# A change to a kernel

A Trainium2 kernel in Tile for eight cores. Each change is traced through the code before it is run; then its result is given, and at the end why.

## The reference

~~~python
import numpy as np
import jax
import jax.numpy as jnp
def _softmax(x, axis=-1):
    return jax.nn.softmax(x, axis=axis)
def _gelu(x):
    return jax.nn.gelu(x, approximate=True)
def _silu(x):
    return jax.nn.silu(x)
def _sigmoid(x):
    return jax.nn.sigmoid(x)
def _layernorm(x, axis=-1, eps=1e-05):
    m = jnp.mean(x, axis=axis, keepdims=True)
    v = jnp.var(x, axis=axis, keepdims=True)
    return (x - m) / jnp.sqrt(v + eps)
def _scatter_add(tgt, idx, src, axis=0):
    return tgt.at[idx].add(src)
def _segment_sum(src, seg, n):
    return jax.ops.segment_sum(src, seg, n)
kernel_name = 'mk_xattn_seq_d1_seqx_r4_17b4b7'
def setup_float32(seed: int=0):
    np.random.seed(seed)
    _w = jnp.asarray
    def _rec_inputs():
        import jax
        import jax.numpy as jnp
        _rk = jax.random.key(0)
        x = -0.000719 + 1.001 * jax.random.normal(jax.random.fold_in(_rk, 1), (8, 512, 320), jnp.float32)
        _lenS = 512 - jax.random.randint(jax.random.fold_in(_rk, 7), (8,), 0, max(1, 512 // 4) + 1, jnp.int32)
        _lenS2 = 512 - jax.random.randint(jax.random.fold_in(_rk, 8), (8,), 0, max(1, 512 // 4) + 1, jnp.int32)
        _ctx_2048P = jax.random.normal(jax.random.fold_in(_rk, 11), (8, 16, 512), jnp.float32)
        _ctx_2048c = jax.random.dirichlet(jax.random.fold_in(_rk, 511), 0.3 * jnp.ones((16,), jnp.float32), (8, 512))
        _ctx_2048t = jnp.einsum('bsk,bkd->bsd', _ctx_2048c, _ctx_2048P)
        _ctx_2048t = _ctx_2048t * jax.lax.rsqrt(jnp.mean(jnp.square(_ctx_2048t)) + 1e-12) * 0.953939
        ctx_2048 = 0.00257118 + 0.99863 * (_ctx_2048t + 0.3 * jax.random.normal(jax.random.fold_in(_rk, 611), (8, 512, 512), jnp.float32))
        fside_S_0 = jax.random.uniform(jax.random.fold_in(_rk, 12), (512,), jnp.float32, 0.0, 0.999706)
        return (x, ctx_2048, fside_S_0)
    x, ctx_2048, fside_S_0 = _rec_inputs()
    def _L0_xattn_setup():
        import jax, jax.numpy as jnp
        import numpy as np
        HEADS = 20
        NUM_TOKENS = 4
        IP_SCALE = 1.0
        SEM_SCALE = 0.5
        RESCALE = 1.0
        EPS = 1e-12
        def _l2norm(x, axis=-1):
            n = jnp.sqrt(jnp.sum(x * x, axis=axis, keepdims=True))
            return x / jnp.maximum(n, EPS)
        key = jax.random.key(0)
        ks = jax.random.split(key, 10)
        B, S, C = (2, 256, 320)
        T, E = (81, 512)
        inp = {'hidden_states': jax.random.normal(ks[0], (B, S, C), jnp.float32), 'encoder_hidden_states': jax.random.normal(ks[1], (B, T, E), jnp.float32), 'spatial_mask': jax.random.uniform(ks[2], (S,), jnp.float32), 'W_q': jax.random.normal(ks[3], (C, C), jnp.float32) * C ** (-0.5), 'W_k': jax.random.normal(ks[4], (E, C), jnp.float32) * E ** (-0.5), 'W_v': jax.random.normal(ks[5], (E, C), jnp.float32) * E ** (-0.5), 'W_k_ip': jax.random.normal(ks[6], (E, C), jnp.float32) * E ** (-0.5), 'W_v_ip': jax.random.normal(ks[7], (E, C), jnp.float32) * E ** (-0.5), 'W_out': jax.random.normal(ks[8], (C, C), jnp.float32) * C ** (-0.5), 'b_out': jnp.zeros((C,), jnp.float32)}
        return inp
    _L0_xattn_all = _L0_xattn_setup()
    _L0_xattn_in = {k: v for k, v in _L0_xattn_all.items() if k in ('W_q', 'W_k', 'W_v', 'W_k_ip', 'W_v_ip', 'W_out', 'b_out')}
    del _L0_xattn_all
    return {'x': x, 'ctx_2048': ctx_2048, 'fside_S_0': fside_S_0, 'L0_xattn_W_q': _L0_xattn_in['W_q'], 'L0_xattn_W_k': _L0_xattn_in['W_k'], 'L0_xattn_W_v': _L0_xattn_in['W_v'], 'L0_xattn_W_k_ip': _L0_xattn_in['W_k_ip'], 'L0_xattn_W_v_ip': _L0_xattn_in['W_v_ip'], 'L0_xattn_W_out': _L0_xattn_in['W_out'], 'L0_xattn_b_out': _L0_xattn_in['b_out']}
def reference_float32(x, ctx_2048, fside_S_0, L0_xattn_W_q, L0_xattn_W_k, L0_xattn_W_v, L0_xattn_W_k_ip, L0_xattn_W_v_ip, L0_xattn_W_out, L0_xattn_b_out):
    import jax
    import jax.numpy as jnp
    def _L0_xattn_ref(hidden_states, encoder_hidden_states, spatial_mask, W_q, W_k, W_v, W_k_ip, W_v_ip, W_out, b_out):
        import jax, jax.numpy as jnp
        import numpy as np
        HEADS = 20
        NUM_TOKENS = 4
        IP_SCALE = 1.0
        SEM_SCALE = 0.5
        RESCALE = 1.0
        EPS = 1e-12
        def _l2norm(x, axis=-1):
            n = jnp.sqrt(jnp.sum(x * x, axis=axis, keepdims=True))
            return x / jnp.maximum(n, EPS)
        B, S, C = hidden_states.shape
        H = HEADS
        Dh = C // H
        attn_scale = Dh ** (-0.5)
        residual = hidden_states
        text_ehs = encoder_hidden_states[:, :-NUM_TOKENS]
        ip_ehs = encoder_hidden_states[:, -NUM_TOKENS:]
        def heads(x):
            return x.reshape(B, -1, H, Dh).transpose(0, 2, 1, 3)
        q = heads(hidden_states @ W_q)
        k_t = heads(text_ehs @ W_k)
        v_t = heads(text_ehs @ W_v)
        scores_t = jnp.einsum('bhsd,bhtd->bhst', q, k_t) * attn_scale
        probs_t = jax.nn.softmax(scores_t, axis=-1)
        text_out = jnp.einsum('bhst,bhtd->bhsd', probs_t, v_t)
        text_out = text_out.transpose(0, 2, 1, 3).reshape(B, S, C)
        k_ip = heads(ip_ehs @ W_k_ip)
        v_ip = heads(ip_ehs @ W_v_ip)
        attn_scores = jnp.einsum('bhsd,bhnd->bhsn', q, k_ip) * attn_scale
        qsem = jnp.einsum('bhst,bte->bhse', probs_t, text_ehs)
        qsem = _l2norm(qsem)
        ip_n = _l2norm(ip_ehs)
        sem = jnp.einsum('bhse,bne->bhsn', qsem, ip_n)
        sem = jax.lax.stop_gradient(sem)
        fused = attn_scores + SEM_SCALE * sem
        probs_ip = jax.nn.softmax(fused, axis=-1)
        probs_ip = probs_ip * spatial_mask[None, None, :, None]
        ip_out = jnp.einsum('bhsn,bhnd->bhsd', probs_ip, v_ip)
        ip_out = ip_out.transpose(0, 2, 1, 3).reshape(B, S, C)
        out = text_out + IP_SCALE * ip_out
        out = out @ W_out + b_out
        out = out + residual
        return out / RESCALE
    x = _L0_xattn_ref(x, ctx_2048, fside_S_0, L0_xattn_W_q, L0_xattn_W_k, L0_xattn_W_v, L0_xattn_W_k_ip, L0_xattn_W_v_ip, L0_xattn_W_out, L0_xattn_b_out)
    return x
_drawn_inputs = setup_float32
def setup_float32(seed=0):
    import zlib
    import numpy as np
    out = dict(_drawn_inputs(seed))
    spreads = {'L0_xattn_b_out': (0.0, 0.1)}
    factors = {}
    for name, (base, spread) in spreads.items():
        noise = np.random.default_rng([zlib.crc32(name.encode()), seed]).standard_normal(out[name].shape)
        drawn = base * np.exp(spread * noise) if base else spread * noise
        out[name] = jnp.asarray(drawn.astype(out[name].dtype))
    for name, factor in factors.items():
        out[name] = (out[name] * factor).astype(out[name].dtype)
    return out
def setup_inputs():
    return {k: jnp.asarray(v).astype(jnp.bfloat16) for k, v in setup_float32(0).items()}
def reference(**inputs):
    out = reference_float32(**{k: v.astype(jnp.float32) for k, v in inputs.items()})
    return jax.tree.map(lambda v: v.astype(jnp.bfloat16), out)
~~~

## The kernel

This version passes the check below.

~~~python
import numpy as np
import ml_dtypes
import concourse.bass as bass
from concourse import mybir
from contextlib import ExitStack
F32 = mybir.dt.float32
BF = mybir.dt.bfloat16
I32 = mybir.dt.int32
ACT = mybir.ActivationFunctionType
ALU = mybir.AluOpType
AX = mybir.AxisListType
ENG = mybir.EngineType
HEADS = [0, 2, 4, 6, 1, 3, 5, 7, 8, 10, 12, 14, 9, 11, 13, 15, 16, 18, 17, 19]
BLK = [0, 0, 1, 1, 2]
TK = [128, 128, 128, 124]
NU = 20
GUARD_STEP = 7
BOUND2 = 120.0 ** 2
def input_shard_spec():
    return {
        "x": (("core_a", "core_b", "hbm"), None, None),
        "ctx_2048": (("core_a", "core_b", "hbm"), None, None),
    }
def _const():
    ident = np.eye(128, dtype=np.float32)
    ind = np.zeros((128, 32), np.float32)
    mq = np.zeros((128, 3, 20), np.float32)
    mv = np.zeros((128, 3, 20), np.float32)
    par = np.zeros((128, 5), np.float32)
    one = np.zeros((128, 5), np.float32)
    for p in range(128):
        ind[p, p // 32] = 1.0
        for blk in range(3):
            c = blk * 128 + (p if blk < 2 else p % 64)
            mq[p, blk, c // 16] = 1
            if blk < 2 or p < 64:
                mv[p, blk, c // 16] = 1
        g, odd = p // 32, (p // 16) % 2
        for quad in range(5):
            want = quad % 2 if quad < 4 else (0 if g < 2 else 1)
            par[p, quad] = 1.0 if odd == want else 0.0
            one[p, quad] = 1.0 if (odd != want and p % 16 == 0) else 0.0
    f = np.concatenate([mq.reshape(128, 60), mv.reshape(128, 60), par, one], 1)
    b = np.concatenate([ident, ind], 1)
    return b.astype(ml_dtypes.bfloat16), f.astype(np.float32)
def kernel(tc, ins, outs):
    nc = tc.nc
    with ExitStack() as st:
        _body(tc, nc, ins, outs[0], st)
def _body(tc, nc, ins, out, st):
    x, ctx, fs = ins["x"], ins["ctx_2048"], ins["fside_S_0"]
    Wq, Wk, Wv = ins["L0_xattn_W_q"], ins["L0_xattn_W_k"], ins["L0_xattn_W_v"]
    Wki, Wvi = ins["L0_xattn_W_k_ip"], ins["L0_xattn_W_v_ip"]
    Wo, bo = ins["L0_xattn_W_out"], ins["L0_xattn_b_out"]
    b_np, f_np = _const()
    b_d = nc.inline_tensor(b_np, name="c_ident")
    f_d = nc.inline_tensor(f_np, name="c_masks")
    PS = bass.MemoryType.PSUM
    pe, dve, act, pool = nc.tensor, nc.vector, nc.scalar, nc.gpsimd
    cst = st.enter_context(tc.tile_pool(name="cst", bufs=1))
    wk = st.enter_context(tc.tile_pool(name="wk", bufs=3))
    fw = st.enter_context(tc.tile_pool(name="fw", bufs=2))
    def ct(shape, dt, name):
        return cst.tile(shape, dt, name=name)
    ctx_sb = ct([128, 4, 512], BF, "ctx_sb")
    x_sb = ct([128, 4, 384], BF, "x_sb")
    wq_sb = ct([128, 3, 384], BF, "wq_sb")
    wk_sb = ct([128, 4, 384], BF, "wk_sb")
    wvg_sb = ct([128, 4, 324], BF, "wvg_sb")
    wki_sb = ct([128, 4, 384], BF, "wki_sb")
    wvi_sb = ct([128, 4, 384], BF, "wvi_sb")
    wf_sb = ct([128, 4, 320], BF, "wf_sb")
    fs_sb = ct([128, 4], BF, "fs_sb")
    cb = ct([128, 160], BF, "cb")
    fm = ct([128, 130], F32, "fm")
    ident, ind = cb[:, 0:128], cb[:, 128:160]
    ctxT = ct([128, 4, 512], BF, "ctxT")
    xT = ct([128, 3, 512], BF, "xT")
    qM = ct([128, 5, 512], BF, "qM")
    kM = ct([128, 5, 512], BF, "kM")
    sq = ct([128, 2, 5, 512], BF, "sq")
    M = ct([128, 4, 512], BF, "M")
    VG = ct([128, 4, 20, 32], BF, "VG")
    E21 = ct([128, 32], BF, "E21")
    ones = ct([128, 128], BF, "ones")
    warm = ct([128, 512], BF, "warm")
    kbd = ct([128, 3, 20, 4], BF, "kbd")
    vbd = ct([128, 3, 20, 4], BF, "vbd")
    ipsq = ct([128, 4, 4], BF, "ipsq")
    ipr = ct([128, 4], F32, "ipr")
    fs32 = ct([128, 4], F32, "fs32")
    gm = ct([128, 8], F32, "gm")
    okb = ct([128, 2], BF, "okb")
    cnt = ct([1, 4], F32, "cnt")
    flag = ct([1, 1], I32, "flag")
    Fs = [ct([128, 512], BF, "F%d" % i) for i in range(2)]
    def r4(w):
        return w.rearrange("(k p) c -> p k c", p=128)
    sy, sc_ = nc.sync, nc.scalar
    sc_.dma_start(cb[:], b_d[:, :])
    sy.dma_start(ctx_sb[:, 0, :], ctx[0, 0:128, :])
    sc_.dma_start(ctx_sb[:, 1, :], ctx[0, 128:256, :])
    sy.dma_start(ctx_sb[:, 2, :], ctx[0, 256:384, :])
    sc_.dma_start(ctx_sb[:, 3, :], ctx[0, 384:512, :])
    pool.dma_start(fm[:], f_d[:, :])
    sy.dma_start(wk_sb[:, :, 0:320], r4(Wk[:, :]))
    sc_.dma_start(x_sb[:, :, 0:320], r4(x[0]))
    sy.dma_start(wq_sb[:, 0:2, 0:320], r4(Wq[0:256, :]))
    sc_.dma_start(wq_sb[0:64, 2, 0:320], Wq[256:320, :])
    sy.dma_start(wvg_sb[:, :, 0:320], r4(Wv[:, :]))
    dve.memset(warm[:], 0.0)
    pool.memset(x_sb[:, :, 320:384], 0.0)
    pool.memset(wq_sb[64:128, 2, 0:320], 0.0)
    pool.memset(ones[:], 1.0)
    pool.memset(E21[:], 0.0)
    pool.memset(E21[:, 21:22], 1.0)
    pool.memset(VG[:], 0.0)
    pool.memset(VG[:, :, :, 16:17], 1.0)
    pool.memset(wf_sb[:, 2:4, :], 0.0)
    for F in Fs:
        pool.memset(F[:, 320:512], 0.0)
        pool.memset(F[:, 464:465], 1.0)
    sy.dma_start(wki_sb[:, :, 0:320], r4(Wki[:, :]))
    sy.dma_start(wvi_sb[:, :, 0:320], r4(Wvi[:, :]))
    sy.dma_start(wf_sb[:, 0:2, :], r4(Wo[0:256, :]))
    sy.dma_start(wf_sb[0:64, 2, :], Wo[256:320, :])
    sy.dma_start(wf_sb[80:81, 3, :], bo[:].rearrange("(o c) -> o c", o=1))
    sy.dma_start(fs_sb[:], fs[:].rearrange("(k p) -> p k", p=128))
    for w in (wk_sb, wq_sb, wki_sb, wvi_sb):
        pool.tensor_copy(w[:, :, 320:384], w[:, :, 256:320])
    act.preload_act_table_set("natural_log_exp_and_others")
    yp = st.enter_context(tc.tile_pool(name="yp", bufs=3, space=PS))
    op = st.enter_context(tc.tile_pool(name="op", bufs=1, space=PS))
    evs = [0]
    def evac(o, i):
        evs[0] += 1
        (dve.tensor_copy if evs[0] % 2 else act.copy)(o, i)
    def kq(blk, tk, tq):
        def lhs(w, kc):
            return w[:, kc, blk * 128:(blk + 1) * 128]
        quads = [q for q in range(5) if BLK[q] == blk]
        for kc in range(4):
            pe.matmul(tk[:], lhs(wk_sb, kc), ctxT[:, kc, :], start=kc == 0, stop=kc == 3)
        for i, q in enumerate(quads):
            p, o = fm[:, 120 + q:121 + q], fm[:, 125 + q:126 + q]
            if i == 0:
                dve.tensor_scalar(kM[:, q, :], tk[:], p, o, ALU.mult, ALU.add)
            else:
                act.activation(kM[:, q, :], tk[:], ACT.Identity, bias=o, scale=p)
        for kc in range(3):
            pe.matmul(tq[:], lhs(wq_sb, kc), xT[:, kc, :], start=kc == 0, stop=kc == 2)
        for i, q in enumerate(quads):
            p = fm[:, 120 + q:121 + q]
            if i == 0:
                dve.tensor_scalar(qM[:, q, :], tq[:], p, None, ALU.mult)
            else:
                act.mul(qM[:, q, :], tq[:], p)
        for q in quads:
            pool.tensor_tensor(sq[:, 0, q, :], kM[:, q, :], kM[:, q, :], ALU.mult)
            pool.tensor_tensor(sq[:, 1, q, :], qM[:, q, :], qM[:, q, :], ALU.mult)
    def ytile(shape, dt=F32):
        return yp.tile(shape, dt, name="y", tag="y")
    def gram(j):
        n = 128 * (j + 1)
        t = ytile([128, 512])
        for ec in range(4):
            pe.matmul(t[:, :n], ctxT[:, ec, j * 128:(j + 1) * 128], ctxT[:, ec, 0:n], start=ec == 0, stop=ec == 3)
        dve.tensor_copy(M[:, j, n - 128:n], t[:, n - 128:n])
        if j:
            act.mul(M[:, j, 0:n - 128], t[:, 0:n - 128], 2.0)
    def ipnorm():
        pool.tensor_tensor(ipsq[:], ctxT[:, :, 508:512], ctxT[:, :, 508:512], ALU.mult)
        pool.tensor_copy(wvg_sb[:, :, 320:324], ctxT[:, :, 508:512])
        t = ytile([128, 4])
        for ec in range(4):
            pe.matmul(t[:], ones[:], ipsq[:, ec, :], start=ec == 0, stop=ec == 3)
        dve.tensor_scalar(ipr[:], t[:], 1e-24, float(2.0 ** 20), ALU.max, ALU.mult)
        act.activation(ipr[:], ipr[:], ACT.Ln)
        act.activation(ipr[:], ipr[:], ACT.Exp, scale=-0.5)
        dve.tensor_scalar(ipr[:], ipr[:], 1024.0, None, ALU.mult)
    def vg(tb):
        t = ytile([128, 324])
        for ec in range(4):
            pe.matmul(t[:], ctxT[:, ec, tb * 128:(tb + 1) * 128], wvg_sb[:, ec, :], start=ec == 0, stop=ec == 3)
        act.copy(VG[:, tb, :, 0:16], t[:, 0:320].rearrange("p (h d) -> p h d", h=20))
        dve.tensor_tensor(VG[:, tb, :, 17:21], t[:, 320:324].unsqueeze(1).broadcast_to([128, 20, 4]),
                          ipr[:].unsqueeze(1).broadcast_to([128, 20, 4]), ALU.mult)
    def ipw():
        dve.tensor_copy(fs32[:], fs_sb[:])
        for (w, bd, off) in ((wki_sb, kbd, 0), (wvi_sb, vbd, 60)):
            t = ytile([128, 3, 4])
            for blk in range(3):
                for ec in range(4):
                    pe.matmul(t[:, blk, :], w[:, ec, blk * 128:blk * 128 + 128], ctxT[:, ec, 508:512], start=ec == 0, stop=ec == 3)
            for blk in range(3):
                dve.tensor_tensor(
                    bd[:, blk, :, :],
                    fm[:, off + blk * 20:off + blk * 20 + 20].unsqueeze(2).broadcast_to([128, 20, 4]),
                    t[:, blk, :].unsqueeze(1).broadcast_to([128, 20, 4]), ALU.mult)
        t = ytile([128, 320])
        for kc in range(3):
            pe.matmul(t[0:80, :], vbd[:, kc, :, :].rearrange("p u n -> p (u n)"), wf_sb[:, kc, :], start=kc == 0, stop=kc == 2)
        act.copy(wf_sb[0:80, 3, :], t[0:80, :])
    P, Z, R, O = {}, {}, {}, {}
    def scores(u, pt=None):
        sb, quad = divmod(u, 5)
        S = sp.tile([128, 4, 512], F32, name="S", tag="S")
        for tb in range(4):
            for g in range(4):
                pe.matmul(S[:, g, tb * 128:(tb + 1) * 128],
                          kM[32 * g:32 * g + 32, quad, tb * 128:(tb + 1) * 128],
                          qM[32 * g:32 * g + 32, quad, sb * 128:(sb + 1) * 128],
                          start=True, stop=True, tile_position=(32 * g, 0))
        if pt is None:
            pt = wk.tile([128, 4, 4, 128], BF, name="P", tag="P")
        P[u] = pt
        for hf in range(2):
            act.activation(pt[:, 2 * hf:2 * hf + 2, :, :].rearrange("p g t s -> p g (t s)"),
                           S[:, 2 * hf:2 * hf + 2, :], ACT.Exp, scale=0.25)
    def Y(u, i):
        y = ytile([128, 512])
        m = TK[i]
        for j in range(i, 4):
            k = TK[j]
            pe.matmul(y[:m, :].rearrange("p (g s) -> p g s", g=4), M[:k, j, i * 128:i * 128 + m], P[u][:k, :, j, :],
                      start=j == i, stop=j == 3)
        dve.tensor_tensor(Z[u][:m, i, :].rearrange("p (g s) -> p g s", g=4),
                          y[:m, :].rearrange("p (g s) -> p g s", g=4), P[u][:m, :, i, :], ALU.mult)
    def ztile(u):
        Z[u] = wk.tile([128, 4, 512], BF, name="Z", tag="Z")
    def outp(u):
        sb, quad = divmod(u, 5)
        o = op.tile([128, 128], F32, name="O", tag="O")
        for j in range(4):
            k = TK[j]
            for g in range(4):
                pe.matmul(o[32 * g:32 * g + 32, :], VG[:k, j, HEADS[quad * 4 + g], :], P[u][:k, g, j, :],
                          start=j == 0, stop=False, tile_position=(0, 32 * g))
        for j in range(4):
            k = TK[j]
            for g in range(4):
                pe.matmul(o[32 * g:32 * g + 32, :], E21[:k, :], Z[u][:k, j, g * 128:(g + 1) * 128],
                          start=False, stop=j == 3, tile_position=(0, 32 * g))
        if sb not in R:
            R[sb] = fw.tile([128, 5, 128], BF, name="R", tag="R")
        act.copy(R[sb][:, quad, :], o[:])
    fin = {}
    def fin0(sb):
        d = fin[sb] = {}
        t = ytile([128, 20, 32], BF)
        for quad in range(5):
            if quad < 4:
                b, a = divmod(quad, 2)
                dst = t[:, b * 8:b * 8 + 8, :].rearrange("p (g a) r -> p a g r", a=2)[:, a]
            else:
                dst = t[:, 16:20, :].rearrange("p (g a) r -> p a g r", a=2)
            pe.transpose(dst, R[sb][:, quad, :], ident)
        T = d["T"] = fw.tile([128, 20, 32], BF, name="Tt", tag="Tt")
        act.copy(T[:], t[:])
        i = ytile([128, 80])
        for quad in range(5):
            pe.matmul(i[:], qM[:, quad, sb * 128:(sb + 1) * 128], kbd[:, BLK[quad], :, :].rearrange("p u n -> p (u n)"),
                      start=quad == 0, stop=quad == 4)
        ips = d["ips"] = fw.tile([128, 80], F32, name="ips", tag="ips")
        act.copy(ips[:], i[:])
    def fin1(sb):
        d = fin[sb]
        T, F = d["T"], Fs[sb % 2]
        sc = d["sc"] = fw.tile([128, 8, 20], F32, name="sc", tag="sc")
        rden, n2, L, r, w = [sc[:, i, :] for i in range(5)]
        dve.reciprocal(rden, T[:, :, 16])
        dve.tensor_tensor(n2, T[:, :, 21], rden, ALU.mult)
        dve.tensor_tensor(n2, n2, rden, ALU.mult)
        dve.tensor_scalar(n2, n2, 1e-24, float(2.0 ** 20), ALU.max, ALU.mult)
        act.activation(L, n2, ACT.Ln)
        act.activation(r, L, ACT.Exp, scale=-0.5)
        dve.tensor_tensor(F[:, 0:320].rearrange("p (u d) -> p u d", u=20), T[:, :, 0:16],
                          rden.unsqueeze(2).broadcast_to([128, 20, 16]), ALU.mult)
    def fin2(sb):
        d = fin[sb]
        T, ips, sc = d["T"], d["ips"], d["sc"]
        big = d["big"] = fw.tile([128, 3, 20, 4], F32, name="big", tag="big")
        rden, n2, L, r, w, mx, sm, rs = [sc[:, i, :] for i in range(8)]
        sem, f1, ee = big[:, 0], big[:, 1], big[:, 2]
        fl = "p u n -> p (u n)"
        dve.tensor_tensor(w, r, rden, ALU.mult)
        dve.tensor_tensor(sem, T[:, :, 17:21], w.unsqueeze(2).broadcast_to([128, 20, 4]), ALU.mult)
        dve.tensor_scalar(sem, sem, float(2.0 ** -10), float(-2.0 ** -10), ALU.min, ALU.max)
        dve.scalar_tensor_tensor(f1.rearrange(fl), sem.rearrange(fl), 2048.0, ips[:], ALU.mult, ALU.add)
        dve.tensor_reduce(mx, f1, AX.X, ALU.max)
        dve.tensor_tensor(f1, f1, mx.unsqueeze(2).broadcast_to([128, 20, 4]), ALU.subtract)
        act.activation(ee, f1, ACT.Exp, scale=0.25)
    def fin3(sb):
        d = fin[sb]
        sc, ee, F = d["sc"], d["big"][:, 2], Fs[sb % 2]
        sm, rs = sc[:, 6, :], sc[:, 7, :]
        dve.tensor_reduce(sm, ee, AX.X, ALU.add)
        dve.reciprocal(rs, sm)
        dve.tensor_scalar(rs, rs, fs32[:, sb:sb + 1], None, ALU.mult)
        dve.tensor_tensor(F[:, 384:464].rearrange("p (u n) -> p u n", u=20), ee,
                          rs.unsqueeze(2).broadcast_to([128, 20, 4]), ALU.mult)
    def fin4(sb):
        d = fin[sb]
        F = Fs[sb % 2]
        t = ytile([128, 4, 128], BF)
        for i in range(4):
            pe.transpose(t[:, i, :], F[:, i * 128:(i + 1) * 128], ident)
        FT = d["FT"] = fw.tile([128, 4, 128], BF, name="FT", tag="FT")
        act.copy(FT[:], t[:])
    def fin5(sb):
        FT = fin[sb]["FT"]
        o = ytile([128, 320])
        for i in range(4):
            pe.matmul(o[:], FT[:, i, :], wf_sb[:, i, :], start=i == 0, stop=i == 3)
        mine = fw.tile([128, 320], BF, name="mine", tag="mine")
        dve.tensor_tensor(mine[:], o[:], x_sb[:, sb, 0:320], ALU.add)
        ev = fw.tile([128, 8, 320], BF, name="ev", tag="ev")
        with tc.collective(replica_groups=[list(range(8))], shared_outs=[ev[:]], sems=1) as cc:
            (recv,) = cc.sems
            inc = cc.remote_dma_broadcast_einops(ev[:], mine[:], remote_sem=recv, repeat="R p f -> S p R f")
            cc.wait_inc(recv, inc, acquire=[ev[:]])
        nc.sync.dma_start(out[:, sb * 128:(sb + 1) * 128, :].rearrange("r p c -> p r c"), ev[:])
    def guard_norms():
        for z in range(2):
            for part in range(2):
                t = ytile([128, 512])
                for g in range(4):
                    pe.matmul(t[32 * g:32 * g + 32, :], ind, sq[:, z, g if part == 0 else 4, :], start=True, stop=True,
                              tile_position=(0, 32 * g))
                dve.tensor_reduce(gm[:, part * 2 + z:part * 2 + z + 1], t[:], AX.X, ALU.max)
    def guard_ok():
        for part in range(2):
            dve.tensor_tensor(gm[:, 4 + part:5 + part], gm[:, 2 * part:2 * part + 1], gm[:, 2 * part + 1:2 * part + 2], ALU.mult)
        dve.tensor_scalar(okb[:], gm[:, 4:6], BOUND2, None, ALU.is_le)
    def guard_flag():
        t = ytile([32, 2])
        pe.matmul(t[:], ones[:, 0:32], okb[:], start=True, stop=True, tile_position=(0, 0))
        dve.tensor_reduce(cnt[:, 0:1], t[0:1, :], AX.X, ALU.add)
        dve.tensor_scalar(flag[:], cnt[:, 0:1], 255.5, None, ALU.is_lt)
    def fallback():
        mx = ct([128, 4], F32, "mx")
        W = ct([128, 128], BF, "Wm")
        for quad in range(5):
            for sb in range(4):
                S = sp.tile([128, 4, 512], F32, name="S", tag="S")
                for g in range(4):
                    pe.matmul(S[:, g, 0:508], qM[32 * g:32 * g + 32, quad, sb * 128:(sb + 1) * 128],
                              kM[32 * g:32 * g + 32, quad, 0:508], start=True, stop=True, tile_position=(32 * g, 0))
                dve.tensor_reduce(mx[:], S[:, :, 0:508], AX.X, ALU.max)
                dve.memset(W[:], 0.0)
                for g in range(4):
                    want = quad % 2 if quad < 4 else (0 if g < 2 else 1)
                    r = 32 * g + 16 * (1 - want)
                    dve.tensor_scalar(W[:, r:r + 1], mx[:, g:g + 1], -1.0, None, ALU.mult)
                t = ytile([128, 128], BF)
                pe.transpose(t[:], W[:], ident)
                v = qM[:, quad, sb * 128:(sb + 1) * 128]
                dve.tensor_tensor(v, v, t[:], ALU.add)
        g = GUARD_STEP
        for u in range(g + 2):
            scores(u, P[u] if u >= g else None)
            if u <= g:
                if u < g:
                    ztile(u)
                for i in range(4):
                    Y(u, i)
            if u < g:
                outp(u)
    steps = {u: [[], []] for u in range(NU + 1)}
    steps[1][0] = [lambda: kq(2, ytile([128, 512]), ytile([128, 512]))]
    steps[1][1] = [ipw]
    steps[4][1] = [guard_norms]
    steps[5][0] = [guard_ok]
    steps[5][1] = [guard_flag]
    for sb in range(3):
        b = GUARD_STEP + 1 if sb == 0 else 5 * sb + 6
        steps[b][0].append(lambda sb=sb: fin0(sb))
        steps[b + 1][0].append(lambda sb=sb: fin1(sb))
        steps[b + 2][0].append(lambda sb=sb: fin2(sb))
        steps[b + 3][0].append(lambda sb=sb: (fin3(sb), fin4(sb)))
        steps[b + 3][1].append(lambda sb=sb: fin5(sb))
    def man():
        return tc.manual_schedule(engines={ENG.PE, ENG.Activation, ENG.DVE})
    def step(u):
        if u + 1 < NU:
            scores(u + 1)
        ztile(u)
        Y(u, 0)
        for f in steps[u][0]:
            f()
        Y(u, 1)
        Y(u, 2)
        Y(u, 3)
        if u in (4, 5):
            outp(u - 1)
            for f in steps[u][1]:
                f()
        else:
            for f in steps[u][1]:
                f()
            outp(u - 1)
    with man():
        with tc.tile_pool(name="pp", bufs=4, space=PS) as pp:
            def ptile(shape, dt):
                return pp.tile(shape, dt, name="pt", tag="pt")
            t = ptile([128, 512], F32)
            for _ in range(8):
                pe.matmul(t[:], warm[:, 0:128], warm[:], start=True, stop=True)
            for tb in range(4):
                t = ptile([128, 4, 128], BF)
                for ec in range(4):
                    pe.transpose(t[:, ec, :], ctx_sb[:, tb, ec * 128:(ec + 1) * 128], ident)
                evac(ctxT[:, :, tb * 128:(tb + 1) * 128], t[:])
            for sb in range(4):
                t = ptile([128, 3, 128], BF)
                for kc in range(3):
                    pe.transpose(t[:, kc, :], x_sb[:, sb, kc * 128:(kc + 1) * 128], ident)
                evac(xT[:, :, sb * 128:(sb + 1) * 128], t[:])
            kq(0, ptile([128, 512], F32), ptile([128, 512], F32))
        sp = st.enter_context(tc.tile_pool(name="sp", bufs=1, space=PS, reuse_waits="tile"))
        gram(3)
        scores(0)
        gram(2)
        gram(1)
        gram(0)
        ipnorm()
        scores(1)
        ztile(0)
        Y(0, 3)
        Y(0, 2)
        kq(1, ytile([128, 512]), ytile([128, 512]))
        Y(0, 1)
        Y(0, 0)
        for tb in range(4):
            vg(tb)
        for u in range(1, GUARD_STEP + 1):
            step(u)
    fv = nc.values_load(flag[0:1, 0:1], engines=[ENG.PE, ENG.Activation, ENG.DVE, ENG.Pool])
    with tc.If(fv != 0):
        fallback()
    with man():
        for u in range(GUARD_STEP + 1, NU):
            step(u)
        outp(NU - 1)
        fin0(3)
        fin1(3)
        fin2(3)
        fin3(3)
        fin4(3)
        fin5(3)
~~~

## The check

Each version is built for the chip and then run in the instruction-level simulator with its race detector on. The run must end, and the outputs must be finite and agree with the reference within bounds. A version can fail by a data race, a semaphore race, a deadlock, NaN or inf, wrong values, a read of memory that it has not written, or a refusal by the build. The simulator fills memory that was never written with NaN and refuses most reads of bytes that still belong to an earlier tile. Tile gives a tile its slot at its first write; tiles of one tag take their slots in the order in which the code first writes them, while other ready work may be reordered; a deadlock over slots is found when the kernel is built. The race detector takes semaphore waits and drains, with what follows from them, as order. Queue order serves between TensorE's matmuls and transposes, except in the row-tile case below; on another engine it does not order a compute instruction's write after an earlier compute instruction's read, whatever the distance. It also counts as data races, when nothing orders them, two engines on one PSUM bank and 32-partition quadrant, reads included; two matmuls from different row tiles of one tiling mode into one bank and quadrant; and two Pool instructions in which different Q7 cores both read or both write the same 16 partitions, the cores being counted from each operand's start partition. A wait on an engine's compute instruction covers its earlier compute instructions. Most reads of SBUF or PSUM bytes last written under another tensor's name are refused, padding included.

## Change 1, to the kernel above

~~~diff
--- before.py
+++ after.py
@@ -14,7 +14,7 @@
 BLK = [0, 0, 1, 1, 2]
 TK = [128, 128, 128, 124]
 NU = 20
-GUARD_STEP = 7
+GUARD_STEP = 5
 BOUND2 = 120.0 ** 2
 def input_shard_spec():
     return {
@@ -76,9 +76,11 @@
     ident, ind = cb[:, 0:128], cb[:, 128:160]
     ctxT = ct([128, 4, 512], BF, "ctxT")
     xT = ct([128, 3, 512], BF, "xT")
-    qM = ct([128, 5, 512], BF, "qM")
+    qM = ct([128, 4, 5, 128], BF, "qM")
     kM = ct([128, 5, 512], BF, "kM")
     sq = ct([128, 2, 5, 512], BF, "sq")
+    R = ct([128, 20, 128], BF, "R")
+    W = ct([128, 5, 128], BF, "W")
     M = ct([128, 4, 512], BF, "M")
     VG = ct([128, 4, 20, 32], BF, "VG")
     E21 = ct([128, 32], BF, "E21")
@@ -117,6 +119,7 @@
     pool.memset(VG[:], 0.0)
     pool.memset(VG[:, :, :, 16:17], 1.0)
     pool.memset(wf_sb[:, 2:4, :], 0.0)
+    pool.memset(W[:], 0.0)
     for F in Fs:
         pool.memset(F[:, 320:512], 0.0)
         pool.memset(F[:, 464:465], 1.0)
@@ -152,12 +155,12 @@
         for i, q in enumerate(quads):
             p = fm[:, 120 + q:121 + q]
             if i == 0:
-                dve.tensor_scalar(qM[:, q, :], tq[:], p, None, ALU.mult)
+                dve.tensor_scalar(qM[:, :, q, :], tq[:].rearrange("p (b s) -> p b s", b=4), p, None, ALU.mult)
             else:
-                act.mul(qM[:, q, :], tq[:], p)
+                act.mul(qM[:, :, q, :], tq[:].rearrange("p (b s) -> p b s", b=4), p)
         for q in quads:
             pool.tensor_tensor(sq[:, 0, q, :], kM[:, q, :], kM[:, q, :], ALU.mult)
-            pool.tensor_tensor(sq[:, 1, q, :], qM[:, q, :], qM[:, q, :], ALU.mult)
+            act.activation(sq[:, 1, q, :].rearrange("p (b s) -> p b s", b=4), qM[:, :, q, :], ACT.Square)
     def ytile(shape, dt=F32):
         return yp.tile(shape, dt, name="y", tag="y")
     def gram(j):
@@ -182,7 +185,10 @@
         t = ytile([128, 324])
         for ec in range(4):
             pe.matmul(t[:], ctxT[:, ec, tb * 128:(tb + 1) * 128], wvg_sb[:, ec, :], start=ec == 0, stop=ec == 3)
-        act.copy(VG[:, tb, :, 0:16], t[:, 0:320].rearrange("p (h d) -> p h d", h=20))
+        act.copy(VG[:, tb, 0:16, 0:16].rearrange("p (b a g) d -> p b a g d", b=2, a=2),
+                 t[:, 0:256].rearrange("p (b g a d) -> p b a g d", b=2, g=4, a=2))
+        act.copy(VG[:, tb, 16:20, 0:16].rearrange("p (a g) d -> p a g d", a=2),
+                 t[:, 256:320].rearrange("p (g a d) -> p a g d", g=2, a=2))
         dve.tensor_tensor(VG[:, tb, :, 17:21], t[:, 320:324].unsqueeze(1).broadcast_to([128, 20, 4]),
                           ipr[:].unsqueeze(1).broadcast_to([128, 20, 4]), ALU.mult)
     def ipw():
@@ -201,49 +207,50 @@
         for kc in range(3):
             pe.matmul(t[0:80, :], vbd[:, kc, :, :].rearrange("p u n -> p (u n)"), wf_sb[:, kc, :], start=kc == 0, stop=kc == 2)
         act.copy(wf_sb[0:80, 3, :], t[0:80, :])
-    P, Z, R, O = {}, {}, {}, {}
-    def scores(u, pt=None):
-        sb, quad = divmod(u, 5)
+    P, Z = {}, {}
+    def scores_at(kq_, qq_, pt):
         S = sp.tile([128, 4, 512], F32, name="S", tag="S")
         for tb in range(4):
             for g in range(4):
-                pe.matmul(S[:, g, tb * 128:(tb + 1) * 128],
-                          kM[32 * g:32 * g + 32, quad, tb * 128:(tb + 1) * 128],
-                          qM[32 * g:32 * g + 32, quad, sb * 128:(sb + 1) * 128],
+                pe.matmul(S[:, g, tb * 128:(tb + 1) * 128], kq_(32 * g, tb), qq_(32 * g),
                           start=True, stop=True, tile_position=(32 * g, 0))
-        if pt is None:
-            pt = wk.tile([128, 4, 4, 128], BF, name="P", tag="P")
-        P[u] = pt
         for hf in range(2):
             act.activation(pt[:, 2 * hf:2 * hf + 2, :, :].rearrange("p g t s -> p g (t s)"),
                            S[:, 2 * hf:2 * hf + 2, :], ACT.Exp, scale=0.25)
-    def Y(u, i):
+    def scores(u):
+        sb, quad = divmod(u, 5)
+        if u not in P:
+            P[u] = wk.tile([128, 4, 4, 128], BF, name="P", tag="P")
+        scores_at(lambda r, tb: kM[r:r + 32, quad, tb * 128:(tb + 1) * 128], lambda r: qM[r:r + 32, sb, quad, :], P[u])
+    def Y_at(p, z, i):
         y = ytile([128, 512])
         m = TK[i]
         for j in range(i, 4):
             k = TK[j]
-            pe.matmul(y[:m, :].rearrange("p (g s) -> p g s", g=4), M[:k, j, i * 128:i * 128 + m], P[u][:k, :, j, :],
+            pe.matmul(y[:m, :].rearrange("p (g s) -> p g s", g=4), M[:k, j, i * 128:i * 128 + m], p[:k, :, j, :],
                       start=j == i, stop=j == 3)
-        dve.tensor_tensor(Z[u][:m, i, :].rearrange("p (g s) -> p g s", g=4),
-                          y[:m, :].rearrange("p (g s) -> p g s", g=4), P[u][:m, :, i, :], ALU.mult)
-    def ztile(u):
-        Z[u] = wk.tile([128, 4, 512], BF, name="Z", tag="Z")
-    def outp(u):
-        sb, quad = divmod(u, 5)
+        dve.tensor_tensor(z[:m, i, :].rearrange("p (g s) -> p g s", g=4),
+                          y[:m, :].rearrange("p (g s) -> p g s", g=4), p[:m, :, i, :], ALU.mult)
+    def Y(u, i):
+        if u not in Z:
+            Z[u] = wk.tile([128, 4, 512], BF, name="Z", tag="Z")
+        Y_at(P[u], Z[u], i)
+    def outp_at(p, z, v, r):
         o = op.tile([128, 128], F32, name="O", tag="O")
         for j in range(4):
             k = TK[j]
             for g in range(4):
-                pe.matmul(o[32 * g:32 * g + 32, :], VG[:k, j, HEADS[quad * 4 + g], :], P[u][:k, g, j, :],
+                pe.matmul(o[32 * g:32 * g + 32, :], v(k, j, g), p[:k, g, j, :],
                           start=j == 0, stop=False, tile_position=(0, 32 * g))
         for j in range(4):
             k = TK[j]
             for g in range(4):
-                pe.matmul(o[32 * g:32 * g + 32, :], E21[:k, :], Z[u][:k, j, g * 128:(g + 1) * 128],
+                pe.matmul(o[32 * g:32 * g + 32, :], E21[:k, :], z[:k, j, g * 128:(g + 1) * 128],
                           start=False, stop=j == 3, tile_position=(0, 32 * g))
-        if sb not in R:
-            R[sb] = fw.tile([128, 5, 128], BF, name="R", tag="R")
-        act.copy(R[sb][:, quad, :], o[:])
+        act.copy(r, o[:])
+    def outp(u):
+        sb, quad = divmod(u, 5)
+        outp_at(P[u], Z[u], lambda k, j, g: VG[:k, j, quad * 4 + g, :], R[:, u, :])
     fin = {}
     def fin0(sb):
         d = fin[sb] = {}
@@ -254,50 +261,54 @@
                 dst = t[:, b * 8:b * 8 + 8, :].rearrange("p (g a) r -> p a g r", a=2)[:, a]
             else:
                 dst = t[:, 16:20, :].rearrange("p (g a) r -> p a g r", a=2)
-            pe.transpose(dst, R[sb][:, quad, :], ident)
+            pe.transpose(dst, R[:, sb * 5 + quad, :], ident)
         T = d["T"] = fw.tile([128, 20, 32], BF, name="Tt", tag="Tt")
         act.copy(T[:], t[:])
         i = ytile([128, 80])
         for quad in range(5):
-            pe.matmul(i[:], qM[:, quad, sb * 128:(sb + 1) * 128], kbd[:, BLK[quad], :, :].rearrange("p u n -> p (u n)"),
+            pe.matmul(i[:], qM[:, sb, quad, :], kbd[:, BLK[quad], :, :].rearrange("p u n -> p (u n)"),
                       start=quad == 0, stop=quad == 4)
         ips = d["ips"] = fw.tile([128, 80], F32, name="ips", tag="ips")
         act.copy(ips[:], i[:])
     def fin1(sb):
         d = fin[sb]
+        e = dve if sb == 3 else pool
         T, F = d["T"], Fs[sb % 2]
         sc = d["sc"] = fw.tile([128, 8, 20], F32, name="sc", tag="sc")
         rden, n2, L, r, w = [sc[:, i, :] for i in range(5)]
         dve.reciprocal(rden, T[:, :, 16])
-        dve.tensor_tensor(n2, T[:, :, 21], rden, ALU.mult)
-        dve.tensor_tensor(n2, n2, rden, ALU.mult)
-        dve.tensor_scalar(n2, n2, 1e-24, float(2.0 ** 20), ALU.max, ALU.mult)
+        e.tensor_tensor(n2, T[:, :, 21], rden, ALU.mult)
+        e.tensor_tensor(n2, n2, rden, ALU.mult)
+        e.tensor_scalar(n2, n2, 1e-24, float(2.0 ** 20), ALU.max, ALU.mult)
         act.activation(L, n2, ACT.Ln)
         act.activation(r, L, ACT.Exp, scale=-0.5)
-        dve.tensor_tensor(F[:, 0:320].rearrange("p (u d) -> p u d", u=20), T[:, :, 0:16],
+        e.tensor_tensor(F[:, 0:320].rearrange("p (u d) -> p u d", u=20), T[:, :, 0:16],
                           rden.unsqueeze(2).broadcast_to([128, 20, 16]), ALU.mult)
     def fin2(sb):
         d = fin[sb]
+        e = dve if sb == 3 else pool
         T, ips, sc = d["T"], d["ips"], d["sc"]
         big = d["big"] = fw.tile([128, 3, 20, 4], F32, name="big", tag="big")
         rden, n2, L, r, w, mx, sm, rs = [sc[:, i, :] for i in range(8)]
         sem, f1, ee = big[:, 0], big[:, 1], big[:, 2]
         fl = "p u n -> p (u n)"
-        dve.tensor_tensor(w, r, rden, ALU.mult)
-        dve.tensor_tensor(sem, T[:, :, 17:21], w.unsqueeze(2).broadcast_to([128, 20, 4]), ALU.mult)
-        dve.tensor_scalar(sem, sem, float(2.0 ** -10), float(-2.0 ** -10), ALU.min, ALU.max)
-        dve.scalar_tensor_tensor(f1.rearrange(fl), sem.rearrange(fl), 2048.0, ips[:], ALU.mult, ALU.add)
+        e.tensor_scalar(w, r, 2048.0, None, ALU.mult)
+        e.tensor_tensor(w, w, rden, ALU.mult)
+        e.tensor_tensor(sem, T[:, :, 17:21], w.unsqueeze(2).broadcast_to([128, 20, 4]), ALU.mult)
+        e.tensor_scalar(sem, sem, 2.0, -2.0, ALU.min, ALU.max)
+        e.tensor_tensor(f1.rearrange(fl), sem.rearrange(fl), ips[:], ALU.add)
         dve.tensor_reduce(mx, f1, AX.X, ALU.max)
-        dve.tensor_tensor(f1, f1, mx.unsqueeze(2).broadcast_to([128, 20, 4]), ALU.subtract)
+        e.tensor_tensor(f1, f1, mx.unsqueeze(2).broadcast_to([128, 20, 4]), ALU.subtract)
         act.activation(ee, f1, ACT.Exp, scale=0.25)
     def fin3(sb):
         d = fin[sb]
+        e = dve if sb == 3 else pool
         sc, ee, F = d["sc"], d["big"][:, 2], Fs[sb % 2]
         sm, rs = sc[:, 6, :], sc[:, 7, :]
         dve.tensor_reduce(sm, ee, AX.X, ALU.add)
         dve.reciprocal(rs, sm)
-        dve.tensor_scalar(rs, rs, fs32[:, sb:sb + 1], None, ALU.mult)
-        dve.tensor_tensor(F[:, 384:464].rearrange("p (u n) -> p u n", u=20), ee,
+        e.tensor_scalar(rs, rs, fs32[:, sb:sb + 1], None, ALU.mult)
+        e.tensor_tensor(F[:, 384:464].rearrange("p (u n) -> p u n", u=20), ee,
                           rs.unsqueeze(2).broadcast_to([128, 20, 4]), ALU.mult)
     def fin4(sb):
         d = fin[sb]
@@ -320,8 +331,8 @@
             inc = cc.remote_dma_broadcast_einops(ev[:], mine[:], remote_sem=recv, repeat="R p f -> S p R f")
             cc.wait_inc(recv, inc, acquire=[ev[:]])
         nc.sync.dma_start(out[:, sb * 128:(sb + 1) * 128, :].rearrange("r p c -> p r c"), ev[:])
-    def guard_norms():
-        for z in range(2):
+    def guard_norms(z):
+        if True:
             for part in range(2):
                 t = ytile([128, 512])
                 for g in range(4):
@@ -339,66 +350,72 @@
         dve.tensor_scalar(flag[:], cnt[:, 0:1], 255.5, None, ALU.is_lt)
     def fallback():
         mx = ct([128, 4], F32, "mx")
-        W = ct([128, 128], BF, "Wm")
-        for quad in range(5):
-            for sb in range(4):
+        pt = ct([128, 4, 4, 128], BF, "ptmp")
+        zt = ct([128, 4, 512], BF, "ztmp")
+        q5 = ct([128, 5, 128], BF, "q5")
+        k1 = ct([128, 512], BF, "k1")
+        q1 = ct([128, 128], BF, "q1")
+        v1 = ct([128, 4, 4, 32], BF, "v1")
+        r1 = ct([128, 128], BF, "r1")
+        with tc.For_i(0, 4, 1) as sb:
+            cur = qM[:, bass.ds(sb, 1), :, :].rearrange("p o q s -> p (o q) s")
+            dve.tensor_copy(q5[:], cur)
+            for quad in range(5):
                 S = sp.tile([128, 4, 512], F32, name="S", tag="S")
                 for g in range(4):
-                    pe.matmul(S[:, g, 0:508], qM[32 * g:32 * g + 32, quad, sb * 128:(sb + 1) * 128],
+                    pe.matmul(S[:, g, 0:508], q5[32 * g:32 * g + 32, quad, :],
                               kM[32 * g:32 * g + 32, quad, 0:508], start=True, stop=True, tile_position=(32 * g, 0))
                 dve.tensor_reduce(mx[:], S[:, :, 0:508], AX.X, ALU.max)
-                dve.memset(W[:], 0.0)
                 for g in range(4):
                     want = quad % 2 if quad < 4 else (0 if g < 2 else 1)
                     r = 32 * g + 16 * (1 - want)
-                    dve.tensor_scalar(W[:, r:r + 1], mx[:, g:g + 1], -1.0, None, ALU.mult)
+                    dve.tensor_scalar(W[:, quad, r:r + 1], mx[:, g:g + 1], -1.0, None, ALU.mult)
                 t = ytile([128, 128], BF)
-                pe.transpose(t[:], W[:], ident)
-                v = qM[:, quad, sb * 128:(sb + 1) * 128]
-                dve.tensor_tensor(v, v, t[:], ALU.add)
+                pe.transpose(t[:], W[:, quad, :], ident)
+                dve.tensor_tensor(q5[:, quad, :], q5[:, quad, :], t[:], ALU.add)
+            dve.tensor_copy(cur, q5[:])
+        with tc.For_i(0, 5, 1) as qd:
+            dve.tensor_copy(k1[:], kM[:, bass.ds(qd, 1), :].rearrange("p o s -> p (o s)"))
+            dve.tensor_copy(q1[:], qM[:, 0, bass.ds(qd, 1), :].rearrange("p o s -> p (o s)"))
+            dve.tensor_copy(v1[:], VG[:, :, bass.ds(qd * 4, 4), :])
+            scores_at(lambda r, tb: k1[r:r + 32, tb * 128:(tb + 1) * 128], lambda r: q1[r:r + 32, :], pt)
+            for i in range(4):
+                Y_at(pt, zt, i)
+            outp_at(pt, zt, lambda k, j, g: v1[:k, j, g, :], r1[:])
+            dve.tensor_copy(R[:, bass.ds(qd, 1), :].rearrange("p o s -> p (o s)"), r1[:])
         g = GUARD_STEP
-        for u in range(g + 2):
-            scores(u, P[u] if u >= g else None)
-            if u <= g:
-                if u < g:
-                    ztile(u)
-                for i in range(4):
-                    Y(u, i)
-            if u < g:
-                outp(u)
-    steps = {u: [[], []] for u in range(NU + 1)}
+        scores(g)
+        scores(g + 1)
+        for i in range(4):
+            Y(g, i)
+    steps = {u: [[], [], [], []] for u in range(NU + 1)}
     steps[1][0] = [lambda: kq(2, ytile([128, 512]), ytile([128, 512]))]
-    steps[1][1] = [ipw]
-    steps[4][1] = [guard_norms]
-    steps[5][0] = [guard_ok]
-    steps[5][1] = [guard_flag]
+    steps[1][3] = [ipw]
+    steps[2][3] = [lambda: guard_norms(0)]
+    steps[3][3] = [lambda: guard_norms(1)]
+    steps[4][1] = [guard_ok]
+    steps[4][3] = [guard_flag]
     for sb in range(3):
-        b = GUARD_STEP + 1 if sb == 0 else 5 * sb + 6
+        b = 5 * sb + 6
         steps[b][0].append(lambda sb=sb: fin0(sb))
-        steps[b + 1][0].append(lambda sb=sb: fin1(sb))
-        steps[b + 2][0].append(lambda sb=sb: fin2(sb))
-        steps[b + 3][0].append(lambda sb=sb: (fin3(sb), fin4(sb)))
-        steps[b + 3][1].append(lambda sb=sb: fin5(sb))
+        steps[b + 1][2].append(lambda sb=sb: fin1(sb))
+        steps[b + 2][1].append(lambda sb=sb: fin2(sb))
+        steps[b + 3][1].append(lambda sb=sb: fin3(sb))
+        steps[b + 4][0].append(lambda sb=sb: fin4(sb))
+        steps[b + 4][2].append(lambda sb=sb: fin5(sb))
     def man():
         return tc.manual_schedule(engines={ENG.PE, ENG.Activation, ENG.DVE})
     def step(u):
         if u + 1 < NU:
             scores(u + 1)
-        ztile(u)
-        Y(u, 0)
-        for f in steps[u][0]:
+        for i in range(3):
+            Y(u, i)
+            for f in steps[u][i]:
+                f()
+        Y(u, 3)
+        outp(u - 1)
+        for f in steps[u][3]:
             f()
-        Y(u, 1)
-        Y(u, 2)
-        Y(u, 3)
-        if u in (4, 5):
-            outp(u - 1)
-            for f in steps[u][1]:
-                f()
-        else:
-            for f in steps[u][1]:
-                f()
-            outp(u - 1)
     with man():
         with tc.tile_pool(name="pp", bufs=4, space=PS) as pp:
             def ptile(shape, dt):
@@ -425,7 +442,6 @@
         gram(0)
         ipnorm()
         scores(1)
-        ztile(0)
         Y(0, 3)
         Y(0, 2)
         kq(1, ytile([128, 512]), ytile([128, 512]))
@@ -435,7 +451,7 @@
             vg(tb)
         for u in range(1, GUARD_STEP + 1):
             step(u)
-    fv = nc.values_load(flag[0:1, 0:1], engines=[ENG.PE, ENG.Activation, ENG.DVE, ENG.Pool])
+    fv = nc.values_load(flag[0:1, 0:1], engines=[ENG.PE, ENG.Activation, ENG.DVE, ENG.Pool, ENG.SP])
     with tc.If(fv != 0):
         fallback()
     with man():
~~~

### Trace

1. Hunks in order.
 - `GUARD_STEP` goes from 7 to 5.
 - `qM` becomes `[128,4,5,128]` (block, quad, column); `R` becomes a constant tile, and `W`, already one in the fallback, moves to the setup as `[128,5,128]`; the per-block `R` of tag "R" goes.
 - `pool.memset(W[:], 0.0)` is added.
 - `kq` writes `qM[:, :, q, :]`; the query half of `sq` moves from Pool to ScalarE `Square`.
 - `vg` writes `VG` in permuted head order with two copies.
 - `scores`, `Y`, `outp` split into `_at` helpers; `Z` is made at its first use; tags P, Z, S, y, O remain.
 - `fin0` reads the new `R` and `qM`; `fin1` to `fin3` run arithmetic on Pool for `sb < 3`; the factor 2048 moves into `w`.
 - `guard_norms` takes `z`.
 - `fallback` gets two `For_i` loops and seven scratch tiles.
 - `steps` gets four slots per step, with a new `fin` timetable; `step` is rewritten; `ztile(0)` goes.
 - `values_load` adds `ENG.SP`.

2. Guard at 5. `step(5)` issues `scores(6)`, `Y(5,0..3)`, `outp(4)`. Afterwards P[5], P[6] and Z[5] are live, and units 0 to 4 have gone into `R[:, 0:5]`. Does the fallback redo exactly this? Its `qd` loop rewrites `R[:, 0..4]` for block 0, then `scores(g)`, `scores(g + 1)` and `Y(g, i)` redo 5 and 6 in place, because `if u not in P` and `if u not in Z` find them. It matches. The flag is written by `guard_flag` at `steps[4][3]`, before the load.

3. `qM` layout. The write takes `tq[:]` as `(b s)` with b=4, so column 128·sb+s goes to `qM[:, sb, q, s]`. The readers in `scores` and `fin0` use `qM[r:r + 32, sb, quad, :]` and `qM[:, sb, quad, :]`, 128 columns each. First trip: u=0 reads block 0, quad 0, written by `kq(0, ...)`. For u=4, quad 4, `scores(4)` is issued in step 3 and `kq(2, ...)` in step 1. All bytes exist before their reads.

4. Permuted `VG`. Position b·8+a·4+g takes source column b·128+g·32+a·16, that is head 8b+2g+a. Positions 0..7 give 0,2,4,6,1,3,5,7; positions 16..19 give 16,18,17,19. Both equal `HEADS`, and `outp` now indexes `quad * 4 + g`. Is the source pattern too deep for ScalarE? Its free dims are b, a, g, d: four. The Trainium skill's SBUF page describes the ISA layout as 4-D step and count pairs besides the partition count, so four fit. The image-token columns 17:21 are equal for all heads apart from nothing that depends on order, so they need no permutation.

5. `sq`. `sq[:, 1, q]` is now written by ScalarE from `qM`, `sq[:, 0, q]` by Pool from `kM`. `guard_norms(0)` in step 2 and `guard_norms(1)` in step 3 read quads 0 to 4; the last, quad 4, is written in step 1. Together they fill `gm[:, 0:4]`, which `guard_ok` in step 4 reads. Closed.

6. Slots of P and Z, three each. P[u+1] is first written in step u and needs P[u-2], whose last reader `outp(u-2)` is in step u-1. Step 2 writes P[3] after step 1 ended with `outp(0)`. Z[0] is first written by `Y(0, 3)`, Z[u] by `Y(u, 0)`. Step 3 needs Z[0] free, and `outp(0)` was in step 1. No cycle. PSUM stays at 3+1+4 = 8 banks.

7. Pool arithmetic in `fin1` to `fin3`. Every operand is `T`, `sc`, `ips`, `big`, `fs32` or `F`, all SBUF, so the ban on PSUM for GpSimd is kept. All start at partition 0, so each Q7 core meets only its own 16 partitions. The algebra: formerly min/max at 2^-10 then times 2048 gave a clamp at ±2; now `w` carries 2048 and the clamp is `2.0, -2.0`. Equal. Reductions and reciprocals stay on VectorE and Tile supplies the waits.

8. Fallback body. `W` was zeroed on Pool under its own name; each quad writes fixed columns r that are overwritten per block, so no stale column arises. `zt` is written on `[:m]` and read on `[:k]` with the same `TK`, so partitions 124..127 of block 3 are not read. The dynamic copies touch indices 0..3 and 0..4, and `qd * 4` reaches 16+4 = 20, the bound of `VG`. Loops need all engines in the branch, and the load adds SP. Whether the builder takes loops inside `If` is not decided by the printed lines; the verdict does not rest on it. Scratch is about 12 KiB, well inside SBUF beside about 125 KiB of other tiles.

9. The timetable of the finishers. The lines are `b = 5 * sb + 6`, with `steps[b + 4][0].append(lambda sb=sb: fin4(sb))` and `steps[b + 4][2].append(lambda sb=sb: fin5(sb))`.
 - sb=0: b=6; `fin0` 6, `fin1` 7, `fin2` 8, `fin3` 9, `fin4` and `fin5` 10. `R[:, 4]` was written in step 5, before `fin0(0)`.
 - sb=1: b=11; the last two in step 15. `R[:, 9]` comes from `outp(9)` in step 10. Good.
 - sb=2: b=16; `fin0` 16, `fin1` 17, `fin2` 18, `fin3` 19, `fin4` and `fin5` 20.

 Is there a step 20? The dictionary has the key, since `steps` covers `range(NU + 1)` with NU=20, so no KeyError is raised. The run loop is `for u in range(GUARD_STEP + 1, NU): step(u)`, u = 6..19. Only `step(u)` calls the hooks, and it takes `steps[u]` of its own u.

10. Does the tail pick up step 20? No hunk follows the `with man():` context after the load, so the tail remains `outp(NU - 1)` and `fin0(3)` to `fin5(3)`. None of these iterates `steps[20]` or calls `fin4(2)` or `fin5(2)`. In the old timetable the latest hook of sb=2 was b+3 = 16+3 = 19, inside the loop; the new offset of 4 moves it out. So `fin4(2)` and `fin5(2)` are dropped.

11. Consequence. `fin5` is the sole writer of the output: `nc.sync.dma_start(out[:, sb * 128:(sb + 1) * 128, :]...)`. It runs for sb=0, 1, 3. Rows 256..383 of all eight batches are never written on any core. The broadcast is skipped on every core alike, so the remaining collectives still match in number and no core waits for a missing one. `Fs[0]` filled by `fin1(2)` and `fin3(2)` merely goes unread; nothing on the device reads the missing FT, `mine` or `ev`. The unwritten output memory holds the simulator's NaN filling, which breaks the finite-output test. Were the output buffer prefilled with finite values, the same rows would instead be wrong.

12. Ranking. The certain fault on every schedule is the lost third block of output, found when outputs are inspected. Less certain is a refusal of the new loops inside the conditional, which no line shows. The guards, slots, Pool operands and permutation close. The forecast is a run that ends, with NaN in output rows 256 to 383.

Verdict before the run: it produces NaN or inf (chance of passing: 2 in 100).

### Result

The version gave wrong values.

~~~text
AssertionError: relative error 5.021723e-01 > 2e-2
assert 0.5021722776511768 < 0.02
~~~

## Trying a fix

Step 10 found it: `fin4(2)` and `fin5(2)` never run. If missing output counts as zero in a norm ratio, likely here, one block of four gives sqrt(1/4) = 0.5, near the message's 0.5022, above its bound 0.02. The tail must run both.

~~~diff
--- before.py
+++ after.py
@@ -459,4 +459,6 @@
             step(u)
         outp(NU - 1)
+        fin4(2)
+        fin5(2)
         fin0(3)
         fin1(3)
~~~

Block 2 gets its transpose, projection, broadcast and store after `fin3(2)` of step 19 and before `fin0(3)`, so all four row blocks are written. `Fs[0]` is not rewritten before then. Tags FT, mine and ev are again used four times over two slots, in block order, and every core has four collectives, as in the passing version. No PSUM is added. The remaining risk is a small numerical fault that the large error hid. Chance of passing: 93 in 100.

The patched version passed the check.

The run confirms that the two hooks were the fault and that four broadcasts pass; the patched version was not run on a chip. The patch cures the fault and keeps the whole change, giving up only the place of `fin4(2)` and `fin5(2)` inside the steps. "The tail must run both" is too strong: appending them to slots of step 19, after `fin3(2)`, is another place, untested.

## Why change 1 failed

The deciding rule comes from the code alone: a listed hook that no call reaches emits no instruction. The old offset `b + 3` gave 19, inside the loop, which protected the earlier kernel. A chip would be harmed too, since the program lacks that store; what its unwritten rows would hold was not run.

The trace in hindsight. Steps 9 and 10 found the cause exactly. Step 11 went wrong: "The unwritten output memory holds the simulator's NaN filling". It carried the check's sentence on unwritten memory over to the external output without support. The message reports a finite error, so the output did not read as NaN here. The printed code does not show how `out` is prefilled, but the trace's own alternative, wrong rows, deserved more weight. Step 12's forecast and the verdict repeat the NaN.

Step 8 left the loops inside `tc.If` open; the runs show that they built, and the patched version keeps them. Its scratch sum holds (12048 bytes), but the other tiles come to about 114 KiB unpadded, so 125 KiB is nearer the total with scratch. Step 4's "equal for all heads apart from nothing that depends on order" is garbled: columns 17:21 are broadcast over all 20 heads. Step 6's "step 1 ended with `outp(0)`" is a slip: `ipw` at `steps[1][3]` runs after it, which leaves the slot order unchanged.

To carry over. When a change shifts hooks in a step table, compute the last index each hook lands on and compare it with the range of the loop that runs them, not with the keys of the table. A hook past that range is lost unless code outside the loop calls it. A lost store need not show as NaN in the output.
